# A change to a kernel

A Trainium2 kernel in raw Bass. Each change is traced through the code before it is run; then its result is given, and at the end why.

## The inputs

From the reference program:

~~~python
kernel_name = 'mk_macaron_d1_jaxref_r8_f244ec'
_drawn_inputs = setup_inputs
def setup_inputs(seed: int=0):
    np.random.seed(seed)
    _w = jnp.asarray
    def _L0_attn_setup():
        import jax, jax.numpy as jnp
        import numpy as np
        B, T, D, P, ALPHA, PR = (4, 512, 128, 64, 4, 64)
        key = jax.random.key(seed)
        ks = jax.random.split(key, 9)
        g = lambda k, shape, scale: jax.random.normal(k, shape, jnp.float32) * scale
        return {'x': jax.random.normal(ks[0], (B, T, D), jnp.float32), 'W_toP': g(ks[1], (D, P), D ** (-0.5)), 'W_U': g(ks[2], (D, P, ALPHA), D ** (-0.5)), 'W_F': g(ks[3], (D, P), D ** (-0.5)), 'W_V': g(ks[4], (P, ALPHA), 1.0), 'W_lam': g(ks[5], (P, PR), P ** (-0.5)), 'B_mat': g(ks[6], (P, PR), P ** (-0.5)), 'C_mat': g(ks[7], (PR, P), PR ** (-0.5)), 'W_fromP': g(ks[8], (P, D), P ** (-0.5))}
    _L0_attn_in = _L0_attn_setup()
    def _L0_ffn_setup():
        import jax, jax.numpy as jnp
        import numpy as np
        HIDDEN = 128
        NUM_EXPERTS = 8
        TOP_K = 2
        B, S = (2, 256)
        key = jax.random.key(seed)
        k1, k2, k3, k4, k5 = jax.random.split(key, 5)
        d, dff, E = (HIDDEN, 4 * HIDDEN, NUM_EXPERTS)
        x = jax.random.normal(k1, (B, S, d), dtype=jnp.float32)
        W1 = jax.random.normal(k2, (E, d, dff), dtype=jnp.float32) * (1.0 / np.sqrt(d))
        b1 = jax.random.normal(k3, (E, dff), dtype=jnp.float32) * 0.01
        W2 = jax.random.normal(k4, (E, dff, d), dtype=jnp.float32) * (1.0 / np.sqrt(dff))
        b2 = jax.random.normal(k5, (E, d), dtype=jnp.float32) * 0.01
        return {'x': x, 'W1': W1, 'b1': b1, 'W2': W2, 'b2': b2}
    _L0_ffn_in = _L0_ffn_setup()
    _d = {'L0_attn_x': _L0_attn_in['x'], 'L0_attn_W_toP': _L0_attn_in['W_toP'], 'L0_attn_W_U': _L0_attn_in['W_U'], 'L0_attn_W_F': _L0_attn_in['W_F'], 'L0_attn_W_V': _L0_attn_in['W_V'], 'L0_attn_W_lam': _L0_attn_in['W_lam'], 'L0_attn_B_mat': _L0_attn_in['B_mat'], 'L0_attn_C_mat': _L0_attn_in['C_mat'], 'L0_attn_W_fromP': _L0_attn_in['W_fromP'], 'L0_ffn_W1': _L0_ffn_in['W1'], 'L0_ffn_b1': _L0_ffn_in['b1'], 'L0_ffn_W2': _L0_ffn_in['W2'], 'L0_ffn_b2': _L0_ffn_in['b2']}
    _x0 = _d['L0_attn_x']
    _d['L0_attn_x'] = jax.random.normal(jax.random.fold_in(jax.random.key(seed), 1), (16, 512, 128), dtype=_x0.dtype)
    del _x0
    return _d
def setup_inputs(seed=0):
    import zlib
    import numpy as np
    out = dict(_drawn_inputs(seed))
    spreads = {}
    factors = {'L0_ffn_b1': 8.0, 'L0_ffn_b2': 8.0}
    for name, (base, spread) in spreads.items():
        noise = np.random.default_rng([zlib.crc32(name.encode()), seed]).standard_normal(out[name].shape)
        drawn = base * np.exp(spread * noise) if base else spread * noise
        out[name] = jnp.asarray(drawn.astype(out[name].dtype))
    for name, factor in factors.items():
        out[name] = (out[name] * factor).astype(out[name].dtype)
    return out
~~~

## The kernel

This version passes the check below. Parts that the changes do not touch are left out, as marked.

~~~python
from contextlib import ExitStack
import concourse.bass as bass
from concourse import mybir
F32, F16, I32 = mybir.dt.float32, mybir.dt.float16, mybir.dt.int32
ALU = mybir.AluOpType
ACT = mybir.ActivationFunctionType
AX = mybir.AxisListType
PE_E, ACT_E, DVE_E = mybir.EngineType.PE, mybir.EngineType.Activation, mybir.EngineType.DVE
P = 128
EPS = 1e-5
def macaron_kernel(nc, x, W_toP, W_U, W_F, W_V, W_lam, B_mat, C_mat, W_fromP, W1, b1, W2, b2, out):
    B, T, D = x.shape
    E, _, DFF = W1.shape
    R = W_lam.shape[1]
    NA = W_U.shape[2]
    N = B * T
    NT = N // P
    FT = 256
    SUB = FT // P
    NJ = N // FT + E - 1
# ... lines 21 to 27 stand in the diff
    GRP = 16
    WS = CH * 2 * P
    assert D == P and T == 4 * P and N // 2 >= 2048 and NJ % 2 == 1 and XC * P == 2 * T
    x_t = x.rearrange("b (t p) d -> p (b t) d", p=P)
    with ExitStack() as ctx:
        def sb(name, shape, dt=F32):
            return ctx.enter_context(nc.sbuf_tensor(name, shape, dt))
        def sem(name):
            return ctx.enter_context(nc.semaphore(name))
        rows = nc.dram_tensor("rows", [N + 1, RW], F32, kind="Internal").ap()
        x1d = nc.dram_tensor("x1d", [N, D], F32, kind="Internal").ap()
        rows_t = rows[1:N + 1, :].rearrange("(t p) d -> p t d", p=P)
        x1_t = x1d.rearrange("(t p) d -> p t d", p=P)
        ps = ctx.enter_context(nc.psum_tensor("ps", [P, 8, 512], F32))
        H = [ps[:, 2 * e:2 * e + 2, :].rearrange("p a (b n) -> p (a b) n", n=FT) for e in range(2)]
        Y = [ps[:, 4 + k, :].rearrange("p (s n) -> p s n", s=SUB) for k in range(2)]
        XTP = ps[:, 6, 0:FT]
        X = sb("X", [P, NT, RW])
        bn = sb("bn", [P, NT, 6])
        w1s = sb("w1s", [P, E, WS], F16)
        w2s = sb("w2s", [P, E, CH, 2 * P], F16)
        w1r = sb("w1r", [P, E, DFF])
        w2r = sb("w2r", [P, E, CH, D])
        b1r = sb("b1r", [E * CH, P])
        b1t = sb("b1t", [P, E * CH])
        b2r = sb("b2r", [P, E, D])
        b2t = sb("b2t", [P, E, D])
# ... lines 55 to 61 stand in the diff
        ident = sb("ident", [P, P])
        ones = sb("ones", [P, P])
        ones16 = sb("ones16", [P, P], F16)
        upper16 = sb("upper16", [P, P], F16)
        ones_row = sb("ones_row", [P, E * NT], F16)
        iota_i = sb("iota_i", [P, P], I32)
        iota_f = sb("iota_f", [P, P])
        iota_h = sb("iota_h", [P, P], F16)
        tokid_i = sb("tokid_i", [P, NT // GRP, GRP], I32)
        tokid = sb("tokid", [P, NT], F16)
        goff = sb("goff", [P, NT // GRP])
        jstart_i = sb("jstart_i", [P, NJ + 1], I32)
        jstart = sb("jstart", [P, NJ + 1])
        cls_s = sb("cls_s", [P, NT])
        r_i = sb("r_i", [P, NT], I32)
# ... lines 77 to 84 left out
        n8_i = sb("n8_i", [P, E], I32)
# ... lines 86 to 88 left out
        a_f = sb("a_f", [P, NT])
        b_h = sb("b_h", [P, NT], F16)
        a_h = sb("a_h", [P, NT], F16)
        a_i = sb("a_i", [P, NT], I32)
        b_i = sb("b_i", [P, NT], I32)
# ... lines 94 to 106 stand in the diff
        l_v = sb("l_v", [P, NT])
# ... lines 108 to 121 stand in the diff
        wt = sb("wt", [P, R])
        wtT = sb("wtT", [R, P])
        wf = sb("wf", [P, R])
        bm = sb("bm", [R, R])
        cm = sb("cm", [R, R])
# ... lines 127 to 135 left out
        XN = [pool2[:, k * XC * D:(k + 1) * XC * D].rearrange("p (t d) -> p t d", d=D) for k in range(2)]
        XT = [pool2[:, (2 + k) * XC * D:(3 + k) * XC * D].rearrange("p (h t) -> p h t", h=2) for k in range(2)]
        FG = pool1[:, 0:T]
        UU, LAM, SS = ([pool1[:, (1 + 2 * i + k) * T:(2 + 2 * i + k) * T] for k in range(2)] for i in range(3))
# ... lines 140 to 143 left out
        zero_row = sem("zero_row")
# ... lines 145 to 155 left out
        stats_ready = sem("stats_ready")
        oh_ready = sem("oh_ready")
        rank_ready = sem("rank_ready")
        sel_ready = sem("sel_ready")
        perm_ready = sem("perm_ready")
# ... lines 161 to 181 stand in the diff
        mev = sem("mev")
        mu = sem("mu")
        mfg = sem("mfg")
        muu = sem("muu")
        mlam = sem("mlam")
        msig = sem("msig")
        mscan = sem("mscan")
# ... lines 189 to 214 stand in the diff
        def _(sp):
            for c in range(2):
                sp.dma_start(X[:, c * XC:(c + 1) * XC, 0:D], x_t[:, c * XC:(c + 1) * XC, :]).then_inc(x_in[c], 16)
            sp.dma_start(w1r[:], W1.rearrange("e d f -> d e f")).then_inc(w_in[0], 16)
            for c in range(2, 5):
                sp.dma_start(X[:, c * XC:(c + 1) * XC, 0:D], x_t[:, c * XC:(c + 1) * XC, :]).then_inc(x_in[c], 16)
            sp.dma_start(w2r[:], W2.rearrange("e (c p) d -> p e c d", p=P)).then_inc(w_in[2], 16)
            for c in range(5, NX):
                sp.dma_start(X[:, c * XC:(c + 1) * XC, 0:D], x_t[:, c * XC:(c + 1) * XC, :]).then_inc(x_in[c], 16)
            sp.dma_start(b1r[:], b1.rearrange("e (c p) -> (e c) p", p=P)).then_inc(w_in[1], 16)
            sp.dma_start(b2r[:], b2.rearrange("e d -> (e d)")[None, :].to_broadcast([P, E * D]).rearrange("p (e d) -> p e d", e=E)).then_inc(w_in[3], 16)
            sp.dma_start(wtop[:], W_toP).then_inc(a_in, 16)
            sp.dma_start(wu[:], W_U).then_inc(a_in, 16)
            sp.dma_start(wv[:], W_V.rearrange("p a -> (p a)")[None, :].to_broadcast([P, R * NA]).rearrange("p (r a) -> p r a", a=NA)).then_inc(a_in, 16)
            sp.dma_start(wf[:], W_F).then_inc(a_in, 16)
            sp.dma_start(bm[:], B_mat).then_inc(a_in, 16)
            sp.dma_start(cm[:], C_mat).then_inc(a_in, 16)
            sp.dma_start(wfp[:], W_fromP).then_inc(a_in, 16)
# ... lines 233 to 246 stand in the diff
                sp.wait_ge(stats_ready, 2 + g + 1)
# ... lines 248 to 255 stand in the diff
            nc.gpsimd.iota(tokid_i[:], [[0, NT // GRP], [P, GRP]], base=1, channel_multiplier=1)
            nc.gpsimd.iota(jstart_i[:], [[FT, NJ + 1]], base=0, channel_multiplier=0).then_inc(const_pool, 1)
            pool.wait_ge(const_dve, 2)
            nc.gpsimd.affine_select(out=ident[:], in_=ident[:], compare_op=ALU.is_equal, fill=0.0, base=0,
                                    pattern=[[-1, P]], channel_multiplier=1)
            nc.gpsimd.affine_select(out=upper16[:], in_=upper16[:], compare_op=ALU.is_gt, fill=0.0, base=0,
                                    pattern=[[1, P]], channel_multiplier=-1).then_inc(const_pool, 1)
            for r in range(2):
                dst = x1d if r == 0 else out.rearrange("b t d -> (b t) d")
# ... lines 265 to 307 stand in the diff
            act.wait_ge(w_in[2], 16)
# ... lines 309 to 348 stand in the diff
                if q >= 2:
                    act.wait_ge(mxt, q - 1)
                for u in range(XC):
                    t = q * XC + u
                    ins = nc.scalar.activation(XN[q % 2][:, u, :], X[:, t, 0:D], ACT.Identity,
                                               bias=nmr[:, t:t + 1], scale=X[:, t, D + 1:D + 2])
                ins.then_inc(mxn, 1)
# ... lines 356 to 381 left out
        def _(pe):
# ... lines 383 to 385 left out
            nc.tensor.transpose(ps[:, 7, 0:E * CH], b1r[:], ident[0:E * CH, 0:E * CH]).then_inc(misc_pe, 1)
# ... lines 387 to 394 left out
            nc.tensor.matmul(ps[:, 6, 0:3], ones[:], sq[:, 0:3], start=True, stop=True).then_inc(misc_pe, 1)
            def sort(r):
# ... lines 397 to 400 left out
                for t in range(NT):
                    if t % GRP == 0:
                        pe.wait_ge(sel_ready, r * (NT // GRP) + t // GRP + 1)
                    g = t // GRP
                    ins = nc.tensor.matmul(ps[:, 7, g * NB:(g + 1) * NB], onehot_b[:, t, :], onehot_a[:, t, :],
# ... lines 406 to 430 stand in the diff
                            nc.tensor.matmul(Y[tile.k][:, s, :], hhi[tile.k][e][:, c, tok], w,
                                             start=first, stop=False, skip_group_check=True)
                            ins = nc.tensor.matmul(Y[tile.k][:, s, 0:P], hlo[tile.k][e][:, c, tok], wh, start=False,
# ... lines 434 to 449 stand in the diff
                            pe.wait_ge(xlo_ready, tile.done())
                        for s in range(SUB):
# ... lines 452 to 464 stand in the diff
            def xpose(q):
                pe.wait_ge(mxn, q + 1)
                if q >= 1:
                    pe.wait_ge(mev, q)
                for u in range(XC):
                    ins = nc.tensor.transpose(ps[:, u // 4, (u % 4) * P:(u % 4 + 1) * P], XN[q % 2][:, u, :], ident[:])
                ins.then_inc(mxt, 1)
            def outp(q):
# ... lines 473 to 475 left out
                for h in range(2):
                    for u in range(4):
                        o = ps[:, 5 + h, u * P:(u + 1) * P]
                        nc.tensor.matmul(o, XT[q % 2][:, h, u * P:(u + 1) * P], m1[:], start=True, stop=False)
                        ins = nc.tensor.matmul(o, SS[q % 2][:, u * P:(u + 1) * P], m2[h][:], start=False, stop=True)
                ins.then_inc(mout, 1)
# ... lines 482 to 501 left out
        @block.vector
        def _(dve):
            v = nc.vector
            count = [0]
            def link(ins):
# ... lines 507 to 513 stand in the diff
            v.memset(ones[:], 1.0)
            v.memset(ones16[:], 1.0)
# ... lines 516 to 523 stand in the diff
            v.memset(goff[:, 0:1], 0.0).then_inc(const_dve, 1)
            dve.wait_ge(const_pool, 1)
            v.tensor_copy(iota_f[:], iota_i[:])
            v.tensor_copy(iota_h[:], iota_i[:])
            v.tensor_copy(jstart[:], jstart_i[:])
            link(v.tensor_copy(tokid[:], tokid_i[:].rearrange("p g t -> p (g t)")))
            def moments(t0, n):
# ... lines 531 to 533 left out
                v.tensor_tensor(a, me, mo, ALU.add)
                v.tensor_tensor(b, me, mo, ALU.subtract)
                link(v.tensor_tensor(c, qe, qo, ALU.add))
                v.tensor_scalar(X[:, s, D], a, 0.5, None, ALU.mult)
                link(v.scalar_tensor_tensor(out=w, in0=b, scalar=0.25, in1=b, op0=ALU.mult, op1=ALU.mult))
                link(v.scalar_tensor_tensor(out=b, in0=c, scalar=1.0 / D, in1=w, op0=ALU.mult, op1=ALU.add))
                link(v.tensor_scalar(w, b, EPS, None, ALU.add))
                link(v.tensor_scalar(yi, w.bitcast(I32), 1, None, ALU.arith_shift_right))
                link(v.tensor_scalar(yi, yi, -1.0, float(0x5F3759DF), ALU.mult, ALU.add))
                g = yi.bitcast(F32)
                for _ in range(4):
                    link(v.tensor_tensor(a, g, g, ALU.mult))
                    link(v.scalar_tensor_tensor(out=c, in0=a, scalar=-0.5, in1=w, op0=ALU.mult, op1=ALU.mult))
                    link(v.scalar_tensor_tensor(out=y, in0=c, scalar=1.5, in1=g, op0=ALU.add, op1=ALU.mult))
                    g = y
                v.tensor_copy(X[:, s, D + 1], y)
            def class_sum(t0, n):
                s = slice(t0, t0 + n)
                link(v.tensor_tensor(l_a[:, s], X[:, s, 0], X[:, s, 1], ALU.add))
                link(v.scalar_tensor_tensor(out=l_b[:, s], in0=X[:, s, D], scalar=-2.0, in1=l_a[:, s],
                                            op0=ALU.mult, op1=ALU.add))
                return v.tensor_tensor(cls_s[:, s], l_b[:, s], l_y[:, s], ALU.mult)
            for g in range(2):
                for c in range(g * NX // 2, (g + 1) * NX // 2):
                    dve.wait_ge(x_in[c], 16)
                    for t in range(c * XC, (c + 1) * XC):
                        ins = v.bn_stats(bn[:, t, :], X[:, t, 0:D])
                link(ins)
# ... lines 562 to 564 left out
            def sort(r):
# ... lines 566 to 569 left out
                v.scalar_tensor_tensor(out=l_a[:], in0=cls_s[:], scalar=0.0, in1=r_a[:], op0=ALU.is_ge, op1=ALU.mult)
                link(v.scalar_tensor_tensor(out=l_b[:], in0=cls_s[:], scalar=0.0, in1=r_b[:], op0=ALU.is_lt,
                                            op1=ALU.mult))
                link(v.tensor_tensor(r_a[:], r_f[:], l_a[:], ALU.subtract))
                link(v.tensor_tensor(r_i[:], r_a[:], l_b[:], ALU.add))
# ... lines 575 to 580 left out
                link(v.tensor_tensor_scan(cum[:], ones_row[:], ps[:, 1, :], 0.0, ALU.mult, ALU.add))
                cum3 = cum[:].rearrange("p (e t) -> p e t", e=E)
                posf = posv[:].rearrange("p e t -> p (e t)")
                v.tensor_tensor(posf, cum[:], ps[:, 0, :], ALU.add)
                link(v.tensor_copy(t8[:, 1:E + 1], cum3[:, :, NT - 1]))
                link(v.tensor_tensor(n8[:], t8[:, 1:E + 1], t8[:, 0:E], ALU.subtract))
                link(v.tensor_scalar(n8_i[:], n8[:], float(FT - 1), None, ALU.add))
                link(v.tensor_scalar(n8_i[:], n8_i[:], 8, 8, ALU.arith_shift_right, ALU.arith_shift_left))
                link(v.tensor_copy(n8[:], n8_i[:]))
                link(v.tensor_tensor_scan(pc[:, 1:E + 1], ones_row[:, 0:E], n8[:], 0.0, ALU.mult, ALU.add))
                link(v.tensor_tensor(sh8[:], pc[:, 0:E], t8[:, 0:E], ALU.subtract))
                link(v.tensor_tensor(posf, posf, ps[:, 1, :], ALU.subtract))
                link(v.tensor_tensor(posv[:], posv[:], sh8[:].rearrange("p (e a) -> p e a", a=1).to_broadcast([P, E, NT]),
                                     ALU.add))
                link(v.tensor_tensor(posv[:], posv[:], oh[:], ALU.mult))
                link(v.tensor_reduce(pos[:], posv[:].rearrange("p e t -> p t e"), AX.X, ALU.add))
# ... lines 597 to 601 left out
                for g in range(NT // GRP):
# ... lines 603 to 606 left out
                                         iota_h[:, None, 0:NB].to_broadcast([P, GRP, NB]), ALU.is_equal))
                    v.tensor_tensor(onehot_b[:, s, :], wide(b_h, P),
                                    iota_h[:, None, :].to_broadcast([P, GRP, P]), ALU.is_equal)
                    v.tensor_tensor(onehot_a[:, s, :], onehot_a[:, s, :], wide(tokid, NB),
# ... lines 611 to 625 stand in the diff
                link(v.tensor_tensor(gm[:], gm[:], goff[:].rearrange("p (g a) -> p g a", a=1).to_broadcast([P, NT // GRP, NB]),
                                     ALU.mult))
                link(v.tensor_tensor(gm[:], gm[:], gp, ALU.add))
# ... lines 629 to 635 stand in the diff
            link(v.tensor_tensor(wu[:], wu[:], wv[:], ALU.mult))
            link(v.tensor_reduce(wt[:], wu[:], AX.X, ALU.add))
            v.tensor_tensor(wt[:], wt[:], wtop[:], ALU.add).then_inc(att_dve, 1)
            dve.wait_ge(misc_pe, 2)
# ... lines 640 to 653 left out
            v.tensor_copy(scl[:, 0:3], ps[:, 6, 0:3])
            link(v.tensor_copy(b1t[:], ps[:, 7, 0:E * CH]))
            link(v.tensor_scalar(scl[:, 2:3], scl[:, 2:3], 4.0, None, ALU.mult))
            link(v.scalar_tensor_tensor(out=scl[:, 0:1], in0=scl[:, 0:1], scalar=4.0 * D, in1=scl[:, 2:3],
                                        op0=ALU.mult, op1=ALU.add))
            link(v.tensor_scalar(sbit[:, 0:2], scl[:, 0:2].bitcast(I32), 23, None, ALU.arith_shift_right))
            link(v.tensor_scalar(sbit[:, 0:2], sbit[:, 0:2], 60.0, None, ALU.max))
            link(v.tensor_scalar(sbit[:, 0:2], sbit[:, 0:2], -1.0, 156.0 + 254.0, ALU.mult, ALU.add))
            link(v.tensor_scalar(sbit[:, 0:2], sbit[:, 0:2], 1, None, ALU.arith_shift_right))
            link(v.tensor_tensor(sbit[:, 2:3], sbit[:, 0:1], sbit[:, 1:2], ALU.add))
            link(v.tensor_scalar(sbit[:, 2:3], sbit[:, 2:3], -1.0, 3.0 * 127.0 - 2.0, ALU.mult, ALU.add))
            link(v.tensor_scalar(scl_i[:, 0:3], sbit[:, 0:3], 23, None, ALU.arith_shift_left))
            link(v.tensor_copy(scl[:, 0:3], scl_i[:, 0:3].bitcast(F32)))
            v.tensor_scalar(b1t[:], b1t[:], scl[:, 0:1], None, ALU.mult).then_inc(scale_ready, 1)
            dve.wait_ge(w_in[3], 16)
            v.tensor_tensor(b2t[:, 0:E - 1, :], b2r[:, 0:E - 1, :], b2r[:, 1:E, :], ALU.add)
            link(v.tensor_tensor(b2t[:, E - 1, :], b2r[:, E - 1, :], b2r[:, 0, :], ALU.add))
            link(v.tensor_scalar(b2t[:], b2t[:], 0.25, None, ALU.mult))
            dve.wait_ge(w_hi, 1)
            v.scalar_tensor_tensor(out=w1s[:, :, DFF:2 * DFF], in0=w1r[:], scalar=scl[:, 0:1], in1=w1s[:, :, 0:DFF],
                                   op0=ALU.mult, op1=ALU.subtract).then_inc(w_split, 1)
            sort(0)
            dve.wait_ge(w_hi, 2)
# ... lines 677 to 725 stand in the diff
                    dve.wait_ge(x1_in[c], 16)
                    for t in range(c * XC, (c + 1) * XC):
                        ins = v.bn_stats(bn[:, t, :], X[:, t, 0:D])
                link(ins)
                moments(2 * g * XC, 2 * XC)
                s = slice(2 * g * XC, 2 * (g + 1) * XC)
                v.scalar_tensor_tensor(out=nmr[:, s], in0=X[:, s, D], scalar=-1.0, in1=l_y[:, s], op0=ALU.mult,
                                       op1=ALU.mult).then_inc(ln2_ready, 1)
            def add_out(q):
                dve.wait_ge(mout, q + 1)
                for h in range(2):
                    s = slice(q * XC + 4 * h, q * XC + 4 * h + 4)
                    ins = v.tensor_tensor(X[:, s, 0:D], X[:, s, 0:D],
                                          ps[:, 5 + h, :].rearrange("p (t d) -> p t d", d=D), ALU.add)
                ins.then_inc(mx2, 1)
                dve.wait_ge(mx2, q + 1)
                for t in range(q * XC, (q + 1) * XC):
                    ins = v.bn_stats(bn[:, t, :], X[:, t, 0:D])
                link(ins)
# ... lines 745 to 749 left out
            for q in range(NPAIR):
# ... lines 751 to 756 left out
                v.tensor_tensor_scan(SS[q % 2][:], LAM[q % 2][:], UU[q % 2][:], 0.0, ALU.mult,
                                     ALU.add).then_inc(mscan, 1)
# ... lines 759 to 765 left out
def kernel(**inputs):
    import numpy as _np
    import concourse.bacc as _bacc
    from concourse import mybir as _mybir
    from concourse.bass_utils import run_bass_kernel_spmd as _run
# ... lines 771 to 781 left out
~~~

## The check

Each version is built for the chip and then run in the instruction-level simulator with its race detector on. The run must end, and the outputs must be finite and agree with the reference within bounds. A version can fail by a data race, a semaphore race, a deadlock, NaN or inf, wrong values, a read of memory that it has not written, or a refusal by the build. The simulator fills memory that was never written with NaN and refuses most reads of bytes that still belong to an earlier tile. The race detector takes semaphore waits and drains, with what follows from them, as order. Queue order serves between TensorE's matmuls and transposes, except in the row-tile case below; on another engine it does not order a compute instruction's write after an earlier compute instruction's read, whatever the distance. It also counts as data races, when nothing orders them, two engines on one PSUM bank and 32-partition quadrant, reads included; two matmuls from different row tiles of one tiling mode into one bank and quadrant; and two Pool instructions in which different Q7 cores both read or both write the same 16 partitions, the cores being counted from each operand's start partition. A wait on an engine's compute instruction covers its earlier compute instructions. Most reads of SBUF or PSUM bytes last written under another tensor's name are refused, padding included.

## Change 1, to the kernel above

~~~diff
--- before.py
+++ after.py
@@ -21,7 +21,9 @@
     NB = NJ * SUB
     CH = DFF // P
     RW = D + 2
-    LOOPED = (NJ - 4) // 2 * 2
+    SLOTS = 4
+    LOOPED = (NJ - SLOTS - 3) // SLOTS * SLOTS
+    AHEAD, BEHIND = 3, 2
     XC = 8
     NX = NT // XC
     NPAIR = B // 2
@@ -55,7 +57,8 @@
         onehot_b = sb("onehot_b", [P, NT, P], F16)
         onehot_a = sb("onehot_a", [P, NT, NB], F16)
         sq = sb("sq", [P, 4])
-        junk = sb("junk", [P, 1024])
+        zeros = sb("zeros", [P, RW])
+        sq_junk = sb("sq_junk", [P, E * CH])
         scl = sb("scl", [P, 4])
         scl_i = sb("scl_i", [P, 4], I32)
         sbit = sb("sbit", [P, 4], I32)
@@ -94,13 +97,15 @@
         gm = sb("gm", [P, NT // GRP, NB])
         g_f = sb("g_f", [P, NB])
         s_f = sb("s_f", [P, NB])
-        places = sb("places", [P, NJ + 3, 2 * SUB], I32)
-        staged = [sb(f"staged{k}", [P, 2 * SUB], I32) for k in range(2)]
+        places = sb("places", [P, NJ + AHEAD + BEHIND, 2 * SUB], I32)
+        staged = sb("staged", [P, SLOTS, 2 * SUB], I32)
         tcmp = sb("tcmp", [P, NJ + 1, E])
-        tcls = sb("tcls", [P, NJ + 2])
-        tcl1 = sb("tcl1", [P, NJ + 2])
-        tabf = sb("tabf", [P, NJ + 1, 8])
-        tab = sb("tab", [P, NJ + 1, 8], I32)
+        tcls = sb("tcls", [P, NJ + 1])
+        tcl1 = sb("tcl1", [P, NJ + 1])
+        tabf = sb("tabf", [P, 5, NJ + 1])
+        tab_w = sb("tab_w", [P, NJ + 1, 2], I32)
+        tab_b1 = sb("tab_b1", [P, NJ + 1, 2], I32)
+        tab_b2 = sb("tab_b2", [P, NJ + 1], I32)
         l_a = sb("l_a", [P, NT])
         l_b = sb("l_b", [P, NT])
         l_c = sb("l_c", [P, NT])
@@ -108,14 +113,14 @@
         l_i = sb("l_i", [P, NT], I32)
         l_y = sb("l_y", [P, NT])
         nmr = sb("nmr", [P, NT])
-        G = [sb(f"G{k}", [P, SUB, RW]) for k in range(2)]
+        G = [sb(f"G{k}", [P, SUB, RW]) for k in range(SLOTS)]
         xn = sb("xn", [P, SUB, D])
         xhi = [sb(f"xhi{k}", [P, FT], F16) for k in range(2)]
         xlo = [sb(f"xlo{k}", [P, FT], F16) for k in range(2)]
         h32 = [sb(f"h32_{e}", [P, CH, FT]) for e in range(2)]
         hhi = [[sb(f"hhi{k}{e}", [P, CH, FT], F16) for e in range(2)] for k in range(2)]
         hlo = [[sb(f"hlo{k}{e}", [P, CH, FT], F16) for e in range(2)] for k in range(2)]
-        O = [sb(f"O{k}", [P, SUB, D]) for k in range(2)]
+        O = [sb(f"O{k}", [P, SUB, D]) for k in range(SLOTS)]
         wtop = sb("wtop", [P, R])
         wu = sb("wu", [P, R, NA])
         wv = sb("wv", [P, R, NA])
@@ -161,21 +166,21 @@
         route_ready = sem("route_ready")
         idx_staged = sem("idx_staged")
         pool_past = sem("pool_past")
-        gath = [sem("gath0"), sem("gath1")]
+        gath = [sem(f"gath{k}") for k in range(SLOTS)]
         xn_ready = sem("xn_ready")
         xt_ready = sem("xt_ready")
         xhi_ready = sem("xhi_ready")
         xlo_ready = sem("xlo_ready")
-        h_ready = sem("h_ready")
-        relu_done = sem("relu_done")
+        h_ready = [sem(f"h_ready{e}") for e in range(2)]
+        relu_done = [sem(f"relu_done{e}") for e in range(2)]
         hi_dve = sem("hi_dve")
         hi_act = sem("hi_act")
-        lo_done = sem("lo_done")
+        lo_done = [sem(f"lo_done{e}") for e in range(2)]
         res_done = sem("res_done")
         y_ready = sem("y_ready")
         y_half = sem("y_half")
         o_ready = sem("o_ready")
-        scat = [sem("scat0"), sem("scat1")]
+        scat = [sem(f"scat{k}") for k in range(SLOTS)]
         ln2_ready = sem("ln2_ready")
         mxn = sem("mxn")
         mxt = sem("mxt")
@@ -189,26 +194,55 @@
         mout = sem("mout")
         mx2 = sem("mx2")
         block = ctx.enter_context(nc.Block())
+        def of_slot(k):
+            return (NJ - k + SLOTS - 1) // SLOTS
         class Tile:
-            def __init__(self, r, t, off):
-                self.r, self.t, self.off, self.k = r, t, off, off % 2
+            def __init__(self, r, t, off, known):
+                self.r, self.t, self.off, self.known = r, t, off, known
+                self.k, self.slot = off % 2, off % SLOTS
             def __add__(self, n):
-                return Tile(self.r, self.t, self.off + n)
+                return Tile(self.r, self.t, self.off + n, self.known)
             def j(self):
-                return self.t * 2 + self.off
-            def done(self, m=1, short=0):
-                return self.t * (2 * m) + (self.r * NJ + self.off + 1) * m - short
-            def slot(self, m):
-                before = self.r * ((NJ + 1) // 2 if self.k == 0 else NJ // 2)
-                return self.t * m + (before + self.off // 2 + 1) * m
-        def steps(eng, r, step):
-            for j in (-1, 0, 1):
-                step(Tile(r, 0, j))
-            with eng.Fori(0, LOOPED // 2) as t:
-                step(Tile(r, t, 2), loop=True)
-                step(Tile(r, t, 3), loop=True)
-            for j in range(2 + LOOPED, NJ + 1):
-                step(Tile(r, 0, j))
+                return self.t * SLOTS + self.off
+            def done(self):
+                count = self.r * NJ + self.off + 1
+                return self.known[count] if self.known else count
+            def moved(self):
+                count = self.r * of_slot(self.slot) + self.off // SLOTS + 1
+                return self.known[-count] if self.known else 16 * SUB * count
+        def steps(eng, r, step, load, last):
+            for j in range(-1, SLOTS):
+                if load:
+                    load(j, 0, 1)
+                step(Tile(r, 0, j, None))
+            with eng.Fori(0, LOOPED // SLOTS) as t:
+                known = {}
+                for off in range(0, 2 * SLOTS + 2):
+                    known[r * NJ + off + 1] = eng.snap(t * SLOTS + (r * NJ + off + 1))
+                first = r * (NJ // SLOTS)
+                for c in range(first + 1, first + 5):
+                    known[-c] = eng.snap(t * (16 * SUB) + 16 * SUB * c)
+                if load:
+                    load(SLOTS, t, SLOTS)
+                for off in range(SLOTS, 2 * SLOTS):
+                    step(Tile(r, t, off, known), loop=True)
+            for j in range(SLOTS + LOOPED, last + 1):
+                if load:
+                    load(j, 0, 1)
+                step(Tile(r, 0, j, None))
+        def table(engine, tab, width, top, back=0):
+            held = {}
+            def load(off, t, n):
+                tiles = [m for m in range(off - back, off + n) if 0 <= m < NJ]
+                if not tiles:
+                    return
+                _, vals = nc.values_load_multi_w_load_instructions(
+                    tab[0:1, bass.ds(t * (SLOTS * width) + tiles[0] * width, len(tiles) * width)], engines=[engine],
+                    min_val=0, max_val=top,
+                    skip_runtime_bounds_check_because="the table is worked out from classes clamped to 0 .. E - 1")
+                for i, m in enumerate(tiles):
+                    held[m] = vals[i * width:(i + 1) * width]
+            return held, load
         def has(tile, loop, ahead):
             return loop or 0 <= tile.off + ahead < NJ
         @block.sync
@@ -233,14 +267,14 @@
             sp.wait_ge(const_dve, 1)
             sp.dma_start(wL[0:R, R:2 * R], W_lam).then_inc(a_in, 16)
             sp.dma_start(wL[R:2 * R, 0:R], W_lam).then_inc(a_in, 16)
-            sp.dma_start(rows[0:1, :], junk[0:1, 0:RW]).then_inc(zero_row, 16)
+            sp.dma_start(rows[0:1, :], zeros[0:1, 0:RW]).then_inc(zero_row, 16)
             for g in range(2):
                 sp.wait_ge(stats_ready, g + 1)
                 s = slice(g * NT // 2, (g + 1) * NT // 2)
                 sp.dma_start(rows_t[:, s, :], X[:, s, :]).then_inc(rows_out[0], 16)
             sp.wait_ge(rows_out[0], 32)
-            sp.wait_ge(scat[0], 16 * SUB * ((NJ + 1) // 2))
-            sp.wait_ge(scat[1], 16 * SUB * (NJ // 2))
+            for k in range(SLOTS):
+                sp.wait_ge(scat[k], 16 * SUB * of_slot(k))
             for c in range(NX):
                 sp.dma_start(X[:, c * XC:(c + 1) * XC, 0:D], x1_t[:, c * XC:(c + 1) * XC, :]).then_inc(x1_in[c], 16)
             for g in range(NPAIR // 2):
@@ -248,8 +282,8 @@
                 s = slice(2 * g * XC, 2 * (g + 1) * XC)
                 sp.dma_start(rows_t[:, s, :], X[:, s, :]).then_inc(rows_out[1], 16)
             sp.wait_ge(rows_out[1], 16 * NPAIR // 2)
-            sp.wait_ge(scat[0], 2 * 16 * SUB * ((NJ + 1) // 2))
-            sp.wait_ge(scat[1], 2 * 16 * SUB * (NJ // 2))
+            for k in range(SLOTS):
+                sp.wait_ge(scat[k], 2 * 16 * SUB * of_slot(k))
         @block.gpsimd
         def _(pool):
             nc.gpsimd.iota(iota_i[:], [[1, P]], base=0, channel_multiplier=0)
@@ -265,43 +299,42 @@
                 def gather(tile, idx):
                     for s in range(SUB):
                         nc.gpsimd.indirect_dma_start(
-                            out=G[tile.k][:, s, :], out_offset=None, in_=rows,
-                            in_offset=bass.IndirectOffsetOnAxis(ap=idx[:, s:s + 1], axis=0)).then_inc(gath[tile.k], 16)
+                            out=G[tile.slot][:, s, :], out_offset=None, in_=rows,
+                            in_offset=bass.IndirectOffsetOnAxis(ap=idx[:, s:s + 1], axis=0)).then_inc(gath[tile.slot], 16)
                 def scatter(tile, idx):
                     for s in range(SUB):
                         nc.gpsimd.indirect_dma_start(
                             out=dst, out_offset=bass.IndirectOffsetOnAxis(ap=idx[:, SUB + s:SUB + s + 1], axis=0),
-                            in_=O[tile.k][:, s, :], in_offset=None,
-                            bounds_check=N - 1, oob_is_err=False).then_inc(scat[tile.k], 16)
+                            in_=O[tile.slot][:, s, :], in_offset=None,
+                            bounds_check=N - 1, oob_is_err=False).then_inc(scat[tile.slot], 16)
                 def step(tile, loop=False):
-                    if loop:
-                        idx = staged[tile.k][:]
-                        nc.gpsimd.tensor_copy(
-                            idx, places[:, bass.ds(tile.j() + 2, 1), :].rearrange("p a b -> p (a b)")).then_inc(idx_staged, 1)
-                        pool.wait_ge(idx_staged, tile.t * 2 + (tile.off - 1 + r * LOOPED))
-                    elif tile.off == -1:
+                    if tile.off == -1:
                         pool.wait_ge(route_ready, 1 + r)
                         pool.wait_ge(rows_out[r], 32 if r == 0 else 16 * (NPAIR // 2))
                         pool.wait_ge(zero_row, 16)
-                        gather(tile + 1, places[:, 0, :])
-                        gather(tile + 2, places[:, 1, :])
+                        for m in range(AHEAD):
+                            gather(tile + 1 + m, places[:, m, :])
                         return
-                    else:
-                        idx = places[:, tile.off + 2, :]
-                    if has(tile, loop, 2):
-                        pool.wait_ge(res_done, tile.done())
+                    idx = staged[:, tile.slot, :] if loop else places[:, tile.off + AHEAD, :]
+                    if has(tile, loop, AHEAD):
+                        if tile.off >= 1:
+                            pool.wait_ge(res_done, (tile + -1).done())
+                        if loop:
+                            nc.gpsimd.tensor_copy(
+                                idx, places[:, bass.ds(tile.j() + AHEAD, 1), :].rearrange("p a b -> p (a b)")).then_inc(
+                                    idx_staged, 1)
+                            pool.wait_ge(idx_staged, tile.t * SLOTS + (tile.off - SLOTS + 1 + r * LOOPED))
                         pool.sem_inc(pool_past, 1)
-                        gather(tile + 2, idx)
-                    if tile.off >= 1:
-                        prev = tile + -1
-                        pool.wait_ge(o_ready, prev.done())
+                        gather(tile + AHEAD, idx)
+                    if tile.off >= BEHIND:
+                        pool.wait_ge(o_ready, (tile + -BEHIND).done())
                         pool.sem_inc(pool_past, 1)
-                        scatter(prev, idx)
-                steps(pool, r, step)
+                        scatter(tile + -BEHIND, idx)
+                steps(pool, r, step, None, NJ - 1 + BEHIND)
         @block.scalar
         def _(act):
             act.wait_ge(const_dve, 1)
-            nc.scalar.activation(sq[:, 3:4], junk[:, 0:1], ACT.Relu)
+            nc.scalar.activation(sq[:, 3:4], zeros[:, 0:1], ACT.Relu)
             act.wait_ge(w_in[0], 16)
             nc.scalar.activation(onehot_b[:, 0:32, :].rearrange("p a b -> p (a b)"), w1r[:].rearrange("p e f -> p (e f)"),
                                  ACT.Square, accum_out=sq[:, 0:1])
@@ -309,40 +342,38 @@
             nc.scalar.activation(onehot_b[:, 32:64, :].rearrange("p a b -> p (a b)"), w2r[:].rearrange("p e c f -> p (e c f)"),
                                  ACT.Square, accum_out=sq[:, 1:2])
             act.wait_ge(misc_pe, 1)
-            nc.scalar.activation(junk[:, 512:512 + E * CH], ps[:, 7, 0:E * CH], ACT.Square,
+            nc.scalar.activation(sq_junk[:], ps[:, 7, 0:E * CH], ACT.Square,
                                  accum_out=sq[:, 2:3]).then_inc(sq_done, 1)
             act.wait_ge(scale_ready, 1)
             nc.scalar.activation(w1s[:, :, 0:DFF], w1r[:], ACT.Identity, scale=scl[:, 0:1]).then_inc(w_hi, 1)
             nc.scalar.activation(w2s[:, :, :, 0:P], w2r[:], ACT.Identity, scale=scl[:, 1:2]).then_inc(w_hi, 1)
             def ffn(r):
-                def relu(tile, e, offs):
-                    act.wait_ge(h_ready, tile.done(2, 1 - e))
+                held, load = table(ACT_E, tab_b1[:].rearrange("p j e -> p (j e)"), 2, (E - 1) * CH)
+                def relu(tile, e):
+                    act.wait_ge(h_ready[e], tile.done())
                     if tile.off >= 1:
-                        act.wait_ge(lo_done, (tile + -1).done(2, 1 - e))
+                        act.wait_ge(lo_done[e], (tile + -1).done())
                     for c in range(CH):
                         ins = nc.scalar.activation(h32[e][:, c, :], H[e][:, c, :], ACT.Relu,
-                                                   bias=b1t[:, bass.ds(offs[e] + c, 1)])
-                    ins.then_inc(relu_done, 1)
+                                                   bias=b1t[:, bass.ds(held[tile.off][e] + c, 1)])
+                    ins.then_inc(relu_done[e], 1)
                 def step(tile, loop=False):
                     if has(tile, loop, 0):
-                        _, offs = nc.values_load_multi_w_load_instructions(
-                            tab[0:1, bass.ds(tile.j(), 1), 4:6].rearrange("p a b -> p (a b)"), engines=[ACT_E],
-                            min_val=0, max_val=(E - 1) * CH)
-                        relu(tile, 0, offs)
+                        relu(tile, 0)
                     if has(tile, loop, 1):
                         nxt = tile + 1
                         act.wait_ge(xt_ready, nxt.done())
                         if tile.off >= 1:
-                            act.wait_ge(h_ready, (tile + -1).done(2))
+                            act.wait_ge(h_ready[1], (tile + -1).done())
                         nc.scalar.activation(xhi[nxt.k][:], XTP, ACT.Copy).then_inc(xhi_ready, 1)
                     if has(tile, loop, 0):
-                        relu(tile, 1, offs)
-                        act.wait_ge(relu_done, tile.done(2))
+                        relu(tile, 1)
+                        act.wait_ge(relu_done[1], tile.done())
                         if tile.off >= 2:
                             act.wait_ge(y_ready, (tile + -2).done())
                         nc.scalar.activation(hhi[tile.k][1][:], h32[1][:], ACT.Copy).then_inc(hi_act, 1)
                 act.wait_ge(route_ready, 1 + r)
-                steps(act, r, step)
+                steps(act, r, step, load, NJ - 1)
             ffn(0)
             def norm(q):
                 act.wait_ge(ln2_ready, q // 2 + 1)
@@ -406,25 +437,28 @@
                                            start=(t == 0), stop=(t == NT - 1), skip_group_check=True)
                 ins.then_inc(perm_ready, 1)
             def ffn(r):
-                def layer1(tile, e, offs):
+                held, load = table(PE_E, tab_w[:].rearrange("p j e -> p (j e)"), 2, (E - 1) * WS, back=1)
+                w1v = w1s[:].rearrange("p e f -> p (e f)")
+                w2v = w2s[:].rearrange("p e c f -> p (e c f)")
+                def layer1(tile, e):
                     pe.wait_ge(xlo_ready, tile.done())
                     if tile.off >= 1:
-                        pe.wait_ge(relu_done, (tile + -1).done(2, 1 - e))
+                        pe.wait_ge(relu_done[e], (tile + -1).done())
                     for c in range(CH):
-                        hi = w1v[:, bass.ds(offs[e] + c * P, P)]
-                        lo = w1v[:, bass.ds(offs[e] + DFF + c * P, P)]
+                        hi = w1v[:, bass.ds(held[tile.off][e] + c * P, P)]
+                        lo = w1v[:, bass.ds(held[tile.off][e] + DFF + c * P, P)]
                         o = H[e][:, c, :]
                         nc.tensor.matmul(o, hi, xhi[tile.k][:], start=True, stop=False)
                         nc.tensor.matmul(o, hi, xlo[tile.k][:], start=False, stop=False)
                         ins = nc.tensor.matmul(o, lo, xhi[tile.k][:], start=False, stop=True)
-                    ins.then_inc(h_ready, 1)
-                def layer2(tile, e, offs):
-                    pe.wait_ge(lo_done, tile.done(2, 1 - e))
+                    ins.then_inc(h_ready[e], 1)
+                def layer2(tile, e):
+                    pe.wait_ge(lo_done[e], tile.done())
                     if e == 0 and tile.off >= 2:
                         pe.wait_ge(o_ready, (tile + -2).done())
                     for c in range(CH):
-                        w = w2v[:, bass.ds(offs[e] + c * 2 * P, 2 * P)]
-                        wh = w2v[:, bass.ds(offs[e] + c * 2 * P, P)]
+                        w = w2v[:, bass.ds(held[tile.off][e] + c * 2 * P, 2 * P)]
+                        wh = w2v[:, bass.ds(held[tile.off][e] + c * 2 * P, P)]
                         for s in range(SUB):
                             tok = slice(s * P, (s + 1) * P)
                             first = e == 0 and c == 0 and s == 0
@@ -434,16 +468,10 @@
                                                    stop=(e == 1 and c == CH - 1), skip_group_check=True)
                     if e == 1:
                         ins.then_inc(y_ready, 1)
-                w1v = w1s[:].rearrange("p e f -> p (e f)")
-                w2v = w2s[:].rearrange("p e c f -> p (e c f)")
                 def step(tile, loop=False):
                     now, nxt, was = has(tile, loop, 0), has(tile, loop, 1), tile.off >= 1
-                    if now or was:
-                        _, offs = nc.values_load_multi_w_load_instructions(
-                            tab[0:1, bass.ds(tile.j(), 1), 0:4].rearrange("p a b -> p (a b)"), engines=[PE_E],
-                            min_val=0, max_val=(E - 1) * WS)
                     if now:
-                        layer1(tile, 0, offs[2:4])
+                        layer1(tile, 0)
                     if nxt:
                         pe.wait_ge(xn_ready, (tile + 1).done())
                         if tile.off >= 0:
@@ -452,13 +480,13 @@
                             ins = nc.tensor.transpose(XTP[:, s * P:(s + 1) * P], xn[:, s, :], ident[:])
                         ins.then_inc(xt_ready, 1)
                     if was:
-                        layer2(tile + -1, 0, offs[0:2])
+                        layer2(tile + -1, 0)
                     if now:
-                        layer1(tile, 1, offs[2:4])
+                        layer1(tile, 1)
                     if was:
-                        layer2(tile + -1, 1, offs[0:2])
+                        layer2(tile + -1, 1)
                 pe.wait_ge(route_ready, 1 + r)
-                steps(pe, r, step)
+                steps(pe, r, step, load, NJ)
             sort(0)
             pe.wait_ge(w_split, 2)
             ffn(0)
@@ -507,7 +535,7 @@
                 count[0] += 1
                 ins.then_inc(dve_step, 1)
                 dve.wait_ge(dve_step, count[0])
-            v.memset(junk[:], 0.0)
+            v.memset(zeros[:], 0.0)
             v.memset(wL[:], 0.0).then_inc(const_dve, 1)
             v.memset(ident[:], 1.0)
             v.memset(upper16[:], 1.0).then_inc(const_dve, 1)
@@ -516,8 +544,6 @@
             v.memset(ones_row[:], 1.0)
             v.memset(t8[:, 0:1], 0.0)
             v.memset(pc[:, 0:1], 0.0)
-            v.memset(tcls[:], 0.0)
-            v.memset(tabf[:], 0.0)
             v.memset(places[:], 0)
             for g in range(1, NT // GRP):
                 v.memset(goff[:, g:g + 1], float(g * GRP * P))
@@ -611,15 +637,16 @@
                                     ALU.mult).then_inc(sel_ready, 1)
                 link(v.tensor_tensor(tcmp[:], jstart[:].rearrange("p (j a) -> p j a", a=1).to_broadcast([P, NJ + 1, E]),
                                      pc[:, None, 1:E + 1].to_broadcast([P, NJ + 1, E]), ALU.is_ge))
-                link(v.tensor_reduce(tcls[:, 1:NJ + 2], tcmp[:], AX.X, ALU.add))
+                link(v.tensor_reduce(tcls[:], tcmp[:], AX.X, ALU.add))
                 link(v.tensor_scalar(tcls[:], tcls[:], float(E - 1), None, ALU.min))
                 link(v.tensor_scalar(tcl1[:], tcls[:], float(E - 1), -float(E), ALU.is_ge, ALU.mult))
                 link(v.scalar_tensor_tensor(out=tcl1[:], in0=tcls[:], scalar=1.0, in1=tcl1[:], op0=ALU.add, op1=ALU.add))
-                for col, src, at, by in ((0, tcls, 0, WS), (1, tcl1, 0, WS), (2, tcls, 1, WS), (3, tcl1, 1, WS),
-                                         (4, tcls, 1, CH), (5, tcl1, 1, CH), (6, tcls, 1, D)):
-                    ins = v.tensor_scalar(tabf[:, :, col], src[:, at:at + NJ + 1], float(by), None, ALU.mult)
+                for col, (src, by) in enumerate(((tcls, WS), (tcl1, WS), (tcls, CH), (tcl1, CH), (tcls, D))):
+                    ins = v.tensor_scalar(tabf[:, col, :], src[:], float(by), None, ALU.mult)
                 link(ins)
-                v.tensor_copy(tab[:], tabf[:])
+                v.tensor_copy(tab_w[:], tabf[:, 0:2, :].rearrange("p c j -> p j c"))
+                v.tensor_copy(tab_b1[:], tabf[:, 2:4, :].rearrange("p c j -> p j c"))
+                v.tensor_copy(tab_b2[:], tabf[:, 4, :])
                 dve.wait_ge(perm_ready, r + 1)
                 gp = ps[:, 7, 0:NT // GRP * NB].rearrange("p (g n) -> p g n", n=NB)
                 link(v.tensor_scalar(gm[:], gp, 0.0, None, ALU.is_gt))
@@ -629,7 +656,7 @@
                 link(v.tensor_reduce(g_f[:], gm[:].rearrange("p g n -> p n g"), AX.X, ALU.add))
                 v.tensor_copy(places[:, 0:NJ, 0:SUB], g_f[:].rearrange("p (j s) -> p j s", s=SUB))
                 link(v.tensor_scalar(s_f[:], g_f[:], 0.0, float(2 * N + 1), ALU.is_equal, ALU.mult))
-                v.scalar_tensor_tensor(out=places[:, 3:NJ + 3, SUB:2 * SUB], in0=g_f[:].rearrange("p (j s) -> p j s", s=SUB),
+                v.scalar_tensor_tensor(out=places[:, AHEAD + BEHIND:, SUB:2 * SUB], in0=g_f[:].rearrange("p (j s) -> p j s", s=SUB),
                                        scalar=-1.0, in1=s_f[:].rearrange("p (j s) -> p j s", s=SUB), op0=ALU.add,
                                        op1=ALU.add).then_inc(route_ready, 1)
             dve.wait_ge(a_in, 16 * 9)
@@ -677,49 +704,55 @@
             v.scalar_tensor_tensor(out=w2s[:, :, :, P:2 * P], in0=w2r[:], scalar=scl[:, 1:2], in1=w2s[:, :, :, 0:P],
                                    op0=ALU.mult, op1=ALU.subtract).then_inc(w_split, 1)
             def ffn(r):
+                held, load = table(DVE_E, tab_b2[:], 1, (E - 1) * D)
+                b2v = b2t[:].rearrange("p e d -> p (e d)")
+                def normalise(tile):
+                    dve.wait_ge(gath[tile.slot], tile.moved())
+                    if tile.off >= 1:
+                        dve.wait_ge(xt_ready, (tile + -1).done())
+                    for s in range(SUB):
+                        g = G[tile.slot]
+                        ins = v.tensor_scalar(xn[:, s, :], g[:, s, 0:D], g[:, s, D:D + 1], g[:, s, D + 1:D + 2],
+                                              ALU.subtract, ALU.mult)
+                    ins.then_inc(xn_ready, 1)
                 def step(tile, loop=False):
+                    if tile.off == -1:
+                        normalise(tile + 1)
                     nxt = tile + 1
-                    if has(tile, loop, 1):
-                        dve.wait_ge(gath[nxt.k], nxt.slot(16 * SUB))
-                        if tile.off >= 0:
-                            dve.wait_ge(xt_ready, tile.done())
-                        for s in range(SUB):
-                            ins = v.tensor_scalar(xn[:, s, :], G[nxt.k][:, s, 0:D], G[nxt.k][:, s, D:D + 1],
-                                                  G[nxt.k][:, s, D + 1:D + 2], ALU.subtract, ALU.mult)
-                        ins.then_inc(xn_ready, 1)
                     if has(tile, loop, 0):
-                        _, offs = nc.values_load_multi_w_load_instructions(
-                            tab[0:1, bass.ds(tile.j(), 1), 6:7].rearrange("p a b -> p (a b)"), engines=[DVE_E],
-                            min_val=0, max_val=(E - 1) * D)
-                        dve.wait_ge(relu_done, tile.done(2, 1))
+                        dve.wait_ge(relu_done[0], tile.done())
                         if tile.off >= 2:
                             dve.wait_ge(y_ready, (tile + -2).done())
                         v.tensor_copy(hhi[tile.k][0][:], h32[0][:]).then_inc(hi_dve, 1)
-                        if tile.off >= 2:
-                            dve.wait_ge(scat[tile.k], (tile + -2).slot(16 * SUB))
-                        bias = b2t[:].rearrange("p e d -> p (e d)")[:, bass.ds(offs[0], D)]
-                        for s in range(SUB):
-                            ins = v.tensor_tensor(O[tile.k][:, s, :], G[tile.k][:, s, 0:D], bias, ALU.add)
-                        ins.then_inc(res_done, 1)
-                        dve.wait_ge(hi_dve, tile.done())
-                        v.tensor_tensor(hlo[tile.k][0][:], h32[0][:], hhi[tile.k][0][:],
-                                        ALU.subtract).then_inc(lo_done, 1)
                     if has(tile, loop, 1):
                         dve.wait_ge(xhi_ready, nxt.done())
                         v.tensor_tensor(xlo[nxt.k][:], XTP, xhi[nxt.k][:], ALU.subtract).then_inc(xlo_ready, 1)
                     if has(tile, loop, 0):
+                        dve.wait_ge(hi_dve, tile.done())
+                        v.tensor_tensor(hlo[tile.k][0][:], h32[0][:], hhi[tile.k][0][:],
+                                        ALU.subtract).then_inc(lo_done[0], 1)
+                        if tile.off >= SLOTS:
+                            dve.wait_ge(scat[tile.slot], (tile + -SLOTS).moved())
+                        for s in range(SUB):
+                            ins = v.tensor_tensor(O[tile.slot][:, s, :], G[tile.slot][:, s, 0:D],
+                                                  b2v[:, bass.ds(held[tile.off][0], D)], ALU.add)
+                        ins.then_inc(res_done, 1)
+                    if has(tile, loop, 2):
+                        normalise(tile + 2)
+                    if tile.off >= 1:
+                        prev = tile + -1
+                        o = O[prev.slot][:]
+                        dve.wait_ge(y_ready, prev.done())
+                        v.scalar_tensor_tensor(out=o, in0=Y[prev.k][:, :, 0:P], scalar=scl[:, 2:3], in1=o, op0=ALU.mult,
+                                               op1=ALU.add).then_inc(y_half, 1)
+                        dve.wait_ge(y_half, prev.done())
+                        v.scalar_tensor_tensor(out=o, in0=Y[prev.k][:, :, P:2 * P], scalar=scl[:, 2:3], in1=o,
+                                               op0=ALU.mult, op1=ALU.add).then_inc(o_ready, 1)
+                    if has(tile, loop, 0):
                         dve.wait_ge(hi_act, tile.done())
                         v.tensor_tensor(hlo[tile.k][1][:], h32[1][:], hhi[tile.k][1][:],
-                                        ALU.subtract).then_inc(lo_done, 1)
-                    if tile.off >= 1:
-                        prev = tile + -1
-                        dve.wait_ge(y_ready, prev.done())
-                        v.scalar_tensor_tensor(out=O[prev.k][:], in0=Y[prev.k][:, :, 0:P], scalar=scl[:, 2:3],
-                                               in1=O[prev.k][:], op0=ALU.mult, op1=ALU.add).then_inc(y_half, 1)
-                        dve.wait_ge(y_half, prev.done())
-                        v.scalar_tensor_tensor(out=O[prev.k][:], in0=Y[prev.k][:, :, P:2 * P], scalar=scl[:, 2:3],
-                                               in1=O[prev.k][:], op0=ALU.mult, op1=ALU.add).then_inc(o_ready, 1)
-                steps(dve, r, step)
+                                        ALU.subtract).then_inc(lo_done[1], 1)
+                steps(dve, r, step, load, NJ)
             ffn(0)
             def ln2(g):
                 for c in (2 * g, 2 * g + 1):
~~~

### Trace

1. Hunks in order.
- Constants: `SLOTS = 4`, `LOOPED`, `AHEAD, BEHIND = 3, 2`.
- `junk` becomes `zeros` and `sq_junk`.
- `places` grows, `staged` becomes one tensor, `tab` splits into `tab_w`, `tab_b1`, `tab_b2`.
- `G` and `O` get four slots.
- `gath` and `scat` become four semaphores each; `h_ready`, `relu_done`, `lo_done` become one per half.
- `Tile` gains `known`; `steps` gains `load` and `last`; `table` is new.
- The SP, Pool, ACT, PE and DVE step bodies use all of this.
- In `sort`, the memsets of `tcls` and `tabf` go, and the scatter columns of `places` shift.

2. Sizes. N=8192, NT=64, E=8, NJ=32+7=39, SUB=2, CH=4, WS=1024. LOOPED=(39-7)//4*4=32. The prologue runs -1..3, the loop has 8 trips of offsets 4..7 (tiles 4..35), and the epilogue starts at 36. It ends at 40 on Pool, 38 on ACT, 39 on PE and DVE. `has` answers True in the loop; the furthest reach is 35+3=38, a real tile.

3. Do the `known` keys cover all uses? Positive keys hold offsets 0..9. Uses run from 4-2=2 to 7+2=9. For `moved`, `of_slot` gives 10, 10, 10, 9. At r=1 the counts run from 9+0+1=10 (slot 3, offset 3) to 10+2+1=13 (slots 0 and 1, offsets 8 and 9). The keys are 10..13. At r=0 counts 1..3 lie in 1..4. Each trip adds one tile per slot, and `t * (16 * SUB) + 16 * SUB * c` adds 32. Closed. Fourteen snapped values live per engine, with ten loaded ones on PE; the printed lines give no register limit.

4. Are the tables indexed correctly? `tcls` now has entry j for tile j, since the leading zero is gone. PE gets the former previous-tile columns from `back=1`. At j=0 it loads [0]; at j=1, [0,1]; in the loop tiles 3..7 from column t*8+6, ten wide, ending at 56+16=72 of 80 on the last trip; at j=36, [35,36]; at j=39, [38]. `layer2(tile + -1, ...)` at offset 4 uses `held[3]`, reloaded each trip. DVE at 39 and every engine at -1 find an empty list and return. The largest w1 access is 7168+512+384+128=8192, exactly the row. The bias accesses end at 32 and 1024. Closed.

5. Do the table bytes exist before the loads? `tensor_reduce(tcls[:], ...)` writes all 40 entries and the five-column loop writes all of `tabf`, followed by `link(ins)`. The three copies swap c and j to match [40,2]. They precede linked `gm` instructions and `route_ready`, on which PE and ACT wait; DVE waited through the links. In round 1 the copies come after `x1_in`, which follows every scatter, hence `y_ready` and all PE loads; DVE's wait on `hi_act` covers ACT's. `zeros` is set before the first `const_dve` increment, which ACT and SP await. `sq_junk` is only written, [128,32] against a [128,32] input. Closed.

6. Pool indices. Step j reads row j+3: the first two columns are gather indices of j+3; the last two were written from row 5 on, so they belong to tile j-2. The initial step gathers 0, 1, 2 from rows 0..2. Step 0 gathers 3, step 35 gathers 38, step 40 reads row 43 of 44 and scatters 38. All 39 tiles move once each way. Closed.

7. Can a gather overwrite a live `G`? Gather j+3 uses slot (j-1)%4. It waits `res_done` of j-1, whose instruction follows `normalise(j-1)` on DVE, so both readers are done. Step 0 has no wait, but slot 3 is unused in round 0; in round 1 `route_ready` follows everything. The previous count on `gath[slot]` was fully awaited before the next two DMAs, so no partial count of one tile can meet another's wait; the Trainium skill's DMA page warns of exactly that sharing. Closed.

8. Can `staged` be rewritten under a DMA? Slot j%4 was last used in step j-4 by gather j-1 and scatter j-6. The copy now follows `wait_ge(res_done, (tile + -1).done())`. That proves gather j-1 finished, and since `res` of j-2 waited `scat` for j-6, the scatter too. `idx_staged` is awaited at 4t+off-3+32r, which is 1 at tile 4 and 32 at tile 35, matching one increment per loop step. Closed.

9. `O`. The residual write waits `scat[tile.slot]` for tile j-4 from offset 4 on. Both scatters of a slot are drained before the next pair can issue. Then `o` is read after `y_ready(prev)`. Does this cover the DVE write by the residual add, given that the Trainium skill says a DRAIN does not protect a same-engine read? PE layer 2 of prev waits `lo_done[1]`, incremented by a later DVE instruction than the residual add, so `y_ready` carries it. The second half waits `y_half`. Closed.

10. Split semaphores. PE increments `h_ready[e]` once per tile, ACT `relu_done[e]`, DVE `lo_done[e]`; all waits use tile counts. `H[e]` (banks 0-1, 2-3) is rewritten after `relu_done[e]` of the previous tile. `h32[e]` is rewritten after `lo_done[e]`; for e=1 DVE waited `hi_act` first, so the ACT copy is read out too. `xhi` waits `h_ready[1]` of the tile two before it, and `xlo` inherits that through `xhi_ready`. `hhi` and `hlo` of parity k wait `y_ready` of j-2, on DVE directly and on ACT directly for half 1. Closed.

11. PSUM. In bank 6 PE writes, ACT reads after `xt_ready`, DVE reads after `xhi_ready`, and PE rewrites after `xlo_ready`. `Y` banks 4 and 5 alternate; layer 2 waits `o_ready` of j-2. Two groups share bank Y[k], but only the very first matmul starts, the case the Trainium skill's PSUM page allows: the columns 0:P continue within the same sums. Closed.

12. `xn` and the new DVE order. `normalise(tile + 2)` waits `xt_ready` of tile+1, so PE has read the single `xn`. Step -1 normalises 0, splits 0, then normalises 1; step 36 does 38. No tile is missed.

13. Is there a cycle? DVE now awaits `y_ready(prev)` before the second half of `lo_done` of tile j. PE's layer 2 of j-1 needs `lo_done` of j-1 (previous DVE step), layer 1 half 1 of j, which needs `relu_done[1]` of j-1, and the transpose of j+1, which needs `xn_ready` of j+1 from DVE step j-1. None needs DVE's later work in step j. `scat` of j-4 needs Pool step j-2: `res_done` j-3 and `o_ready` j-4, both done in DVE step j-3. `gath` of j+2 needs Pool step j-1: `res_done` j-2. At tile 38 PE's last transpose is gone by `has`, and step 39 finishes `o_ready` 38, releasing Pool step 40. Closed.

14. Final SP waits are 32·of_slot(k) and 64·of_slot(k): 320, 320, 320, 288 in round 0, matching the tiles per slot. Space changes by under 1 KiB.

15. Weighing: no fault was found. The riskiest access is the rewrite of `staged` under an offset read, closed by the moved `res_done` wait. What remains is the builder: the new keyword of the load helper and register use of the snapped values, neither decided by printed lines. The forecast is a pass.

Verdict before the run: it passes the check (chance of passing: 80 in 100).

### Result

The version passed the check.

## Why change 1 passed

A near version failed with a data race:

~~~text
RaceCondition: Single-core race (core 0)
WRITE(staged) without proper synchronization with prior op READ(staged) that updates scat3 to 16, but this WRITE only waited on scat3 >= 0.
Prior Instruction I-233 :  PL DMACopy out=[dt.float32@x1d_set:[[128, 8192], [1, 128]]] in=[dt.float32@O3_set:[[256, 128], [1, 128]], dt.int32@staged_set+6:[[16, 128], [1, 1]], R[Pool_val_8191_231]] queue=qPoolDynamic mode=Copy oob_is_err=False cce_op=AluOpType.bypass single_packet=False ant_dge_precooked=False  update:S[scat3]+=16
Current Instruction I-185 :  PL TensorCopy out=[dt.int32@staged_set:[[16, 128], [1, 16]]] in=[dt.int32@places_set:R[Pool_tmp_194][[176, 128], [1, 16]]]  update:S[idx_staged]++1
~~~

From that version to this one (the hunks that bear on the fault; 2 others are left out):

~~~diff
--- before.py
+++ after.py
@@ -305,9 +308,4 @@
                             in_=O[tile.slot][:, s, :], in_offset=None,
                             bounds_check=N - 1, oob_is_err=False).then_inc(scat[tile.slot], 16)
-                def stage(off, t, n):
-                    if n > 1:
-                        nc.gpsimd.tensor_copy(staged[:], places[:, bass.ds(t * SLOTS + off + AHEAD, SLOTS), :]).then_inc(
-                            idx_staged, 1)
-                        pool.wait_ge(idx_staged, t + (1 + r * LOOPED // SLOTS))
                 def step(tile, loop=False):
                     if tile.off == -1:
@@ -322,5 +320,10 @@
                         if tile.off >= 1:
                             pool.wait_ge(res_done, (tile + -1).done())
-                            pool.sem_inc(pool_past, 1)
+                        if loop:
+                            nc.gpsimd.tensor_copy(
+                                idx, places[:, bass.ds(tile.j() + AHEAD, 1), :].rearrange("p a b -> p (a b)")).then_inc(
+                                    idx_staged, 1)
+                            pool.wait_ge(idx_staged, tile.t * SLOTS + (tile.off - SLOTS + 1 + r * LOOPED))
+                        pool.sem_inc(pool_past, 1)
                         gather(tile + AHEAD, idx)
                     if tile.off >= BEHIND:
@@ -328,5 +331,5 @@
                         pool.sem_inc(pool_past, 1)
                         scatter(tile + -BEHIND, idx)
-                steps(pool, r, step, stage, NJ - 1 + BEHIND)
+                steps(pool, r, step, None, NJ - 1 + BEHIND)
         @block.scalar
         def _(act):
~~~

The place most easily broken is the reuse of `staged` while an indirect DMA may still be reading its offsets. Step j rewrites slot j%4, last read in step j-4 by gather j-1 and by the scatter of tile j-6. The copy now stands after `pool.wait_ge(res_done, (tile + -1).done())`. The residual add of tile j-1 waited for gather j-1. The earlier add of tile j-2 waited `scat[tile.slot]` for tile j-6. One wait therefore covers both readers.

The near version copied all of `staged[:]` at the head of each trip, in `stage`, before that step's `res_done` wait. Its message names the pair: I-233, a scatter from `O3` with offsets at `staged+6`, which is slot 1, column 2, so tile 3 in step 5; and I-185, the whole-tensor copy, "only waited on scat3 >= 0". By the code, step 7 had waited for `res_done` of tile 6 and `o_ready` of tile 5, and both reach `scat` only as far as tile 2. In the passing version slot 1 is rewritten in step 9, after `res_done` of tile 8, and tile 7's add had waited for tile 3's scatter.

The rule is the check's: waits order accesses, and Pool's issue order does not order a compute instruction's write after an earlier compute instruction's or DMA's read. The DMA skill page likewise has only the full completion semaphore show that a DMA has finished.

On a chip. No chip run of this version is shown, and a pass in the simulator leaves that open.

The trace in hindsight. The forecast was right. Step 8 decided it, naming the same two readers and the wait that covers them, and the near version's race shows what that wait prevents. Step 3 has two false bounds: "Uses run from 4-2=2 to 7+2=9". The lowest tile whose `done()` is called in the loop is 1, through the `o_ready` wait in `layer2(tile + -1, 0)`, and the highest is 8, through `nxt.done()` and the `xt_ready` wait in `normalise(tile + 2)`; tile 9 is used only by `moved()`, with a negative key. The keys cover all of these. Step 5 says that "The three copies swap c and j"; only those into `tab_w` and `tab_b1` do, while `tab_b2` takes `tabf[:, 4, :]` unswapped. Step 1 puts the removed memsets of `tcls` and `tabf` in `sort`; they stood among the opening memsets of the DVE block, before `sort` is defined. Neither slip changes a conclusion. The doubts left open in step 15, the load helper's new keyword and the registers for snapped values, rested on unseen builder behaviour; the pass settles them for this build.

To carry over. When index staging for indirect DMAs is moved or batched, list for each staging slot the last gather and scatter that read it, and check that a wait before the rewrite reaches the completion semaphores of both.
